# A change to a kernel

A Trainium2 kernel in Tile for eight cores. Each change is traced through the code before it is run; then its result is given, and at the end why.

## The inputs

From the reference program:

~~~python
kernel_name = 'mk_flamingo_gated_d2_seqx_r4_b24d50'
~~~

The reference program's inputs, by name, type and shape, before any split over the cores:

~~~text
x: bfloat16 [8, 112, 1024]
ctx_4096: bfloat16 [8, 375, 1024]
g_xattn: bfloat16 [2]
g_ffn: bfloat16 [2]
L0_xattn_Wq: bfloat16 [1024, 4096]
L0_xattn_Wk: bfloat16 [1024, 1024]
L0_xattn_Wv: bfloat16 [1024, 1024]
L0_xattn_Wo: bfloat16 [4096, 1024]
L0_xattn_q_norm_w: bfloat16 [128]
L0_xattn_k_norm_w: bfloat16 [128]
L0_ffn_weight: bfloat16 [1024, 1024]
L1_xattn_Wq: bfloat16 [1536, 1024]
L1_xattn_Wk: bfloat16 [384, 1024]
L1_xattn_Wv: bfloat16 [384, 1024]
L1_xattn_Wo: bfloat16 [1024, 1536]
L1_ffn_A: bfloat16 [8, 16, 1024]
L1_ffn_B: bfloat16 [8, 1024, 16]
L1_ffn_Wr: bfloat16 [8, 1024]
L1_ffn_br: bfloat16 [8]
~~~

## The kernel

This version passes the check below.

~~~python
import concourse.bass as bass
from concourse import mybir
from concourse.kernels.custom_comms.operand import get_peer_info
from concourse.libnrt import ArmIdentity
from concourse.masks import make_identity
AF = mybir.ActivationFunctionType
ALU = mybir.AluOpType
AX = mybir.AxisListType
BF = mybir.dt.bfloat16
F32 = mybir.dt.float32
L0 = 16
X0 = 128
NQ = 112
NC_ = 375
NKV = NQ + NC_
D = 1024
G0 = 8
HD1 = 96
def input_shard_spec():
    b = ("core_a", "core_b", "hbm")
    return {"x": (b, None, None), "ctx_4096": (b, None, None)}
def _bcast_rows(ap, parts, n, offset=0):
    return bass.AP(tensor=ap.tensor, offset=ap.offset + offset, ap=[[0, parts], [1, n]])
def kernel(tc, ins, outs):
    nc = tc.nc
    x = ins["x"][0]
    ctx = ins["ctx_4096"][0]
    out = outs[0]
    v, s, t, gp, sp = nc.vector, nc.scalar, nc.tensor, nc.gpsimd, nc.sync
    with tc.sbuf_pool(name="const", bufs=1) as cp, \
         tc.sbuf_pool(name="w", bufs=1) as wp, \
         tc.sbuf_pool(name="act", bufs=1) as ap_, \
         tc.sbuf_pool(name="ring", bufs=2) as rp, \
         tc.psum_pool(name="ps", bufs=1) as pp:
        def psum(tag, bufs, shape=(128, 512), dt=F32, name=None):
            return pp.tile(list(shape), dt, tag=tag, bufs=bufs, name=name or tag)
        sched = tc.manual_schedule(engines={mybir.EngineType.PE, mybir.EngineType.DVE, mybir.EngineType.SP, mybir.EngineType.Pool, mybir.EngineType.Activation})
        sched.__enter__()
        sync_dep = mybir.DependencyInfo(mybir.DependencyClass.Sync, mybir.DependencyReason.DATA)
        wq_hist = []
        def wload(out_, in_, lag=3):
            d = gp.dma_start(out=out_, in_=in_)
            if len(wq_hist) >= lag:
                tc.add_manual_dep(d.ins, wq_hist[-lag].ins.name, sync_dep, reason="bound the queued weight traffic")
            wq_hist.append(d)
        RB = 12
        def wtile(shape, name, dt=BF):
            return wp.tile(shape, dt, tag="w0", bufs=RB, name=name)
        xT = ap_.tile([128, 8, NQ], BF, name="xT")
        hT = ap_.tile([128, 8, 512], BF, name="hT")
        xtail = ap_.tile([128, 8, 16], BF, name="xtail")
        sp.dma_start_transpose(out=hT[:, :, 128:496], in_=ctx[0:368, :])
        sp.dma_start_transpose(out=xT[:], in_=x[:, :])
        sp.dma_start_transpose(out=xtail[:], in_=ctx[359:375, :])
        g4 = cp.tile([128, 4], BF, name="g4")
        s.dma_start(out=g4[:, 0:2], in_=_bcast_rows(ins["g_xattn"][:], 128, 2))
        s.dma_start(out=g4[:, 2:4], in_=_bcast_rows(ins["g_ffn"][:], 128, 2))
        qkw = cp.tile([128, 2], BF, name="qkw")
        brb = cp.tile([NQ, 8], BF, name="brb")
        wr = cp.tile([8, D], BF, name="wr")
        wk_src = ins["L0_xattn_Wk"].rearrange("(k p) n -> p k n", p=128)
        wk0 = []
        for c in range(2):
            w_ = wtile([128, 8, 512], "wk0")
            for e in range(2):
                wload(w_[:, :, 256 * e:256 * e + 256], wk_src[:, :, 512 * c + 256 * e:512 * c + 256 * e + 256], lag=8)
            wk0.append(w_)
            if c == 0:
                gp.dma_start(out=qkw[:, 0:1], in_=ins["L0_xattn_q_norm_w"][:].rearrange("(p o) -> p o", o=1))
                gp.dma_start(out=qkw[:, 1:2], in_=ins["L0_xattn_k_norm_w"][:].rearrange("(p o) -> p o", o=1))
        wq_src = ins["L0_xattn_Wq"].rearrange("(k p) n -> p k n", p=128)
        wo_src = ins["L0_xattn_Wo"].rearrange("(c p) n -> p c n", p=128)
        wqs, wos = {}, {}
        def load_wq(g):
            wq = wqs[g] = wtile([128, 8, 512], "wq")
            for e in range(2):
                wload(wq[:, :, 256 * e:256 * e + 256], wq_src[:, :, 512 * g + 256 * e:512 * g + 256 * e + 256])
        def load_wo(g):
            wo = wos[g] = wtile([128, 4, D], "wo")
            for e in range(2):
                wload(wo[:, 2 * e:2 * e + 2, :], wo_src[:, 4 * g + 2 * e:4 * g + 2 * e + 2, :])
        ident = cp.tile([128, 128], BF, name="ident")
        make_identity(nc, ident[:])
        load_wq(0)
        wv0 = []
        wv_src = ins["L0_xattn_Wv"].rearrange("(k p) n -> p k n", p=128)
        for c in range(2):
            w_ = wtile([128, 8, 512], "wv0")
            for e in range(2):
                wload(w_[:, :, 256 * e:256 * e + 256], wv_src[:, :, 512 * c + 256 * e:512 * c + 256 * e + 256])
            wv0.append(w_)
            if c == 0:
                load_wq(1)
                load_wo(0)
        ones_mean = cp.tile([128, 128], BF, name="ones_mean")
        v.memset(ones_mean[:], 1.0 / D)
        ones = cp.tile([128, 128], BF, name="ones")
        v.memset(ones[:], 1.0)
        eps = cp.tile([128, 3], F32, name="eps")
        v.memset(eps[:, 0:1], 1e-5)
        v.memset(eps[:, 1:2], 1e-6)
        v.memset(eps[:, 2:3], 128.0 * 1e-6)
        tg = cp.tile([128, 4], F32, name="tg")
        s.activation(out=tg[:], in_=g4[:], func=AF.Tanh)
        s.preload_act_table_set("natural_log_exp_and_others")
        tg16 = cp.tile([128, 1], F32, name="tg16")
        wqk = cp.tile([128, 1], F32, name="wqk")
        identf = cp.tile([128, 128], F32, name="identf")
        P = [cp.tile([NQ, 4, 512], BF, name=f"P{i}") for i in range(3)]
        for p_ in P:
            v.memset(p_[:, :, 0:L0], 0.0)
            v.memset(p_[:, :, L0 + NKV:512], 0.0)
        v.memset(hT[:, :, 0:L0], 0.0)
        h1 = ap_.tile([128, 8, 128], BF, name="h1")
        v.memset(h1[:, :, 0:L0], 0.0)
        class LayerNorm:
            def mean(self, src, tag):
                mp = psum(tag, 1, name="mp")
                for k in range(8):
                    t.matmul(mp[:, 0:NQ], ones_mean[:], src[:, k, :], start=k == 0, stop=k == 7)
                self.xc = rp.tile([128, 8, NQ], BF, tag="xc", bufs=1, name="xc")
                v.tensor_tensor(out=self.xc[:], in0=src[:], in1=mp[:, 0:NQ].unsqueeze(1).broadcast_to([128, 8, NQ]), op=ALU.subtract)
                self.sq = rp.tile([128, 8, NQ], BF, tag="sq", bufs=1, name="sq")
                s.activation(out=self.sq[:], in_=self.xc[:], func=AF.Square)
            def var(self, tag):
                vp = psum(tag, 1, name="vp")
                for k in range(8):
                    t.matmul(vp[:, 0:NQ], ones_mean[:], self.sq[:, k, :], start=k == 0, stop=k == 7)
                lnv = rp.tile([128, NQ], F32, tag="lnv", bufs=1, name="lnv")
                s.activation(out=lnv[:], in_=vp[:, 0:NQ], func=AF.Ln, bias=eps[:, 0:1])
                self.rstd = rp.tile([128, NQ], F32, tag="rstd", bufs=1, name="rstd")
                s.activation(out=self.rstd[:], in_=lnv[:], func=AF.Exp, scale=-0.5)
            def normed(self, dst):
                v.tensor_tensor(out=dst, in0=self.xc[:], in1=self.rstd[:].unsqueeze(1).broadcast_to([128, 8, NQ]), op=ALU.mult)
        filler = []
        def fill(ns):
            while filler and ns > 0:
                cost, fn = filler.pop(0)
                fn()
                ns -= cost
        KT = ap_.tile([128, 8, 512], BF, tag="kvA", name="KT")
        V0 = ap_.tile([128, 4, D], BF, tag="kvB", name="V0")
        kps, ksqs = {}, {}
        def k_ctx(h):
            kp = kps[h] = psum("sc", 3, name="kp") if h % 5 < 3 else psum("o", 2, name="kp")
            for k in range(8):
                t.matmul(kp[:, NQ:NKV], wk0[h // 4][:, k, 128 * (h % 4):128 * (h % 4) + 128], hT[:, k, X0:L0 + NKV], start=k == 0, stop=k == 7)
        def k_lat(h):
            kp = kps[h]
            for k in range(8):
                t.matmul(kp[:, 0:NQ], wk0[h // 4][:, k, 128 * (h % 4):128 * (h % 4) + 128], hT[:, k, L0:X0], start=k == 0, stop=k == 7)
            ksq = ksqs[h] = rp.tile([128, NKV], BF, tag="ksq", name="ksq")
            s.activation(out=ksq[:], in_=kp[:, 0:NKV], func=AF.Square)
        def k_norm(h):
            kp = kps[h]
            ss = psum(("av", "fl")[h % 2], 1, name="ss")
            t.matmul(ss[:, 0:NKV], ones[:], ksqs[h][:], start=True, stop=True)
            rk = rp.tile([128, NKV], F32, tag="rk", name="rk")
            s.activation(out=rk[:], in_=ss[:, 0:NKV], func=AF.Ln, scale=1.0 / 128.0, bias=eps[:, 1:2])
            s.activation(out=rk[:], in_=rk[:], func=AF.Exp, scale=-0.5)
            v.scalar_tensor_tensor(out=KT[:, h, 0:NKV], in0=kp[:, 0:NKV], scalar=wqk[:], in1=rk[:], op0=ALU.mult, op1=ALU.mult)
        def queue_proj(cost, mm, evac, tag="fl", bufs=1):
            box = []
            def step(k):
                if k == 0:
                    box.append(psum(tag, bufs, name="flp"))
                mm(box[0], k)
                if k == 7:
                    evac(box[0])
            for k in range(8):
                filler.append((cost, lambda k=k: step(k)))
        tok = lambda j: slice(128 * j, min(128 * j + 128, L0 + NKV))
        rows_of = lambda j: min(128, L0 + NKV - 128 * j)
        def q_v0(j, c, tag, bufs):
            rows = rows_of(j)
            def mm(p_, k):
                t.matmul(p_[0:rows, :], hT[:, k, tok(j)], wv0[c][:, k, :], start=k == 0, stop=k == 7)
            def evac(p_):
                if c == 0:
                    v.tensor_copy(out=V0[0:rows, j, 0:512], in_=p_[0:rows, :])
                else:
                    s.copy(out=V0[0:rows, j, 512:1024], in_=p_[0:rows, :])
            queue_proj(263, mm, evac, tag, bufs)
        QTs, rqs, PTs = {}, {}, {}
        qps, qsqs, smx, ATs = {}, {}, {}, {}
        def q_proj(g, half):
            wq = wqs[g]
            if half == 0:
                qps[g] = psum("q", 1, name="qp")
            qp = qps[g]
            for h in (2 * half, 2 * half + 1):
                for k in range(8):
                    t.matmul(qp[:, NQ * h:NQ * h + NQ], wq[:, k, 128 * h:128 * h + 128], hT[:, k, L0:X0], start=k == 0, stop=k == 7)
            if half == 1:
                qsq = qsqs[g] = rp.tile([128, 4 * NQ], BF, tag="qsq", name="qsq")
                s.activation(out=qsq[:], in_=qp[:, 0:4 * NQ], func=AF.Square)
                QT = QTs[g] = rp.tile([128, 4 * NQ], BF, tag="QT", name="QT")
                v.tensor_copy(out=QT[:], in_=qp[:, 0:4 * NQ])
        def q_norm(g):
            qsq = qsqs[g]
            qn = psum("av", 1, name="qn")
            for h in range(4):
                t.matmul(qn[0:NQ, h:h + 1], qsq[:, NQ * h:NQ * h + NQ], ones[:, 0:1], start=True, stop=True)
            lnq = rp.tile([NQ, 4], F32, tag="lnq", name="lnq")
            s.activation(out=lnq[:], in_=qn[0:NQ, 0:4], func=AF.Ln, bias=eps[0:NQ, 2:3])
            rq = rqs[g] = rp.tile([NQ, 4], F32, tag="rq", name="rq")
            s.activation(out=rq[:], in_=lnq[:], func=AF.Exp, scale=-0.5)
        def sm_tiles(key):
            smx[key] = [rp.tile([NQ, 4], F32, tag=n, name=n) for n in ("mx", "nb", "sm", "ri")]
        keys = slice(L0, L0 + NKV)
        def score0(g, h):
            if h == 0:
                sm_tiles(g)
            mx, nb, sm, ri = smx[g]
            Pt, sca = P[g % 3], rqs[g][:, h:h + 1]
            sc = psum("sc", 3, name="sc")
            t.matmul(sc[0:NQ, 0:NKV], QTs[g][:, NQ * h:NQ * h + NQ], KT[:, g, 0:NKV], start=True, stop=True)
            v.tensor_reduce(out=mx[:, h:h + 1], in_=sc[0:NQ, 0:NKV], op=ALU.max, axis=AX.X)
            v.tensor_scalar(out=nb[:, h:h + 1], in0=mx[:, h:h + 1], scalar1=sca, scalar2=-1.0, op0=ALU.mult, op1=ALU.mult)
            s.activation(out=Pt[:, h, keys], in_=sc[0:NQ, 0:NKV], func=AF.Exp, bias=nb[:, h:h + 1], scale=sca, accum_out=sm[:, h:h + 1])
        def norm0(g, h):
            _, _, sm, ri = smx[g]
            Pt = P[g % 3]
            v.reciprocal(out=ri[:, h:h + 1], in_=sm[:, h:h + 1])
            v.tensor_scalar(out=Pt[:, h, keys], in0=Pt[:, h, keys], scalar1=ri[:, h:h + 1], scalar2=None, op0=ALU.mult)
            if h == 3:
                PT = PTs[g] = rp.tile([128, 16, NQ], BF, tag="PT", bufs=2, name="PT")
                sp.dma_start_transpose(out=PT[:], in_=Pt[:].rearrange("p h c -> p (h c)"))
        def attend(g):
            PTv = PTs[g][:].rearrange("p (h j) q -> p j h q", j=4)
            av = psum("av", 1, name="av")
            for j in range(4):
                rows = rows_of(j)
                t.matmul(av[:, 0:4 * NQ].rearrange("p (h q) -> p h q", h=4), V0[0:rows, j, 128 * g:128 * g + 128], PTv[0:rows, j], start=j == 0, stop=j == 3)
            AT = ATs[g] = rp.tile([128, 4 * NQ], BF, tag="AT", name="AT")
            s.copy(out=AT[:], in_=av[:, 0:4 * NQ])
        def o_mm(g, h, n):
            o_ = (oA, oB)[n // 4]
            t.matmul(o_[:, NQ * (n % 4):NQ * (n % 4) + NQ], wos[g][:, h, 128 * n:128 * n + 128], ATs[g][:, NQ * h:NQ * h + NQ],
                     start=(g == 0 and h == 0 and n % 4 == 0), stop=(g == G0 - 1 and h == 3), skip_group_check=True)
        def o_proj(g, half):
            for h in (2 * half, 2 * half + 1):
                for n in range(8):
                    o_mm(g, h, n)
        LAG = 2
        wk1 = wp.tile([128, 8, 384], BF, name="wk1")
        wv1 = wp.tile([128, 8, 384], BF, name="wv1")
        load_wo(1)
        for g in range(2, G0):
            load_wq(g)
            load_wo(g)
        wf = []
        wf_src = ins["L0_ffn_weight"].rearrange("(k p) n -> p k n", p=128)
        for c in range(2):
            w_ = wtile([128, 8, 512], "wf")
            for e in range(2):
                wload(w_[:, :, 256 * e:256 * e + 256], wf_src[:, :, 512 * c + 256 * e:512 * c + 256 * e + 256])
            wf.append(w_)
        gp.dma_start(out=brb[:], in_=_bcast_rows(ins["L1_ffn_br"][:], NQ, 8))
        gp.dma_start(out=wr[:], in_=ins["L1_ffn_Wr"][:, :])
        KT1 = ap_.tile([HD1, 4, NKV], BF, name="KT1")
        V1 = ap_.tile([128, 4, 384], BF, name="V1")
        def q_k1(h, tag="fl", bufs=1):
            def mm(p_, k):
                t.matmul(p_[0:HD1, 0:NC_], wk1[:, k, HD1 * h:HD1 * h + HD1], hT[:, k, X0:L0 + NKV], start=k == 0, stop=k == 7)
            def evac(p_):
                s.copy(out=KT1[:, h, NQ:NKV], in_=p_[0:HD1, 0:NC_])
            queue_proj(193, mm, evac, tag, bufs)
        def q_v1(j, tag="fl", bufs=1):
            rows = rows_of(j)
            def mm(p_, k):
                t.matmul(p_[0:rows, 0:384], hT[:, k, tok(j)], wv1[:, k, :], start=k == 0, stop=k == 7)
            def evac(p_):
                s.copy(out=V1[0:rows, j, :], in_=p_[0:rows, 0:384])
            queue_proj(198, mm, evac, tag, bufs)
        for j in range(4):
            q_v0(j, 0, *(("fl", 1) if j == 2 else ("o", 2)))
        for j in range(4):
            q_v0(j, 1, "fl", 1)
        ln0 = LayerNorm()
        ln0_mean = ln0.mean
        v.tensor_copy(out=hT[:, :, 496:503], in_=xtail[:, :, 9:16])
        k_ctx(0)
        ln0.mean(xT, "q")
        k_ctx(1)
        ln0.var("q")
        ln0.normed(hT[:, :, L0:X0])
        v.tensor_tensor(out=wqk[:], in0=qkw[:, 0:1], in1=qkw[:, 1:2], op=ALU.mult)
        v.tensor_scalar(out=tg16[:], in0=tg[:, 3:4], scalar1=16.0, scalar2=None, op0=ALU.mult)
        for h in range(8):
            if h < 6:
                k_ctx(h + 2)
            k_lat(h)
            if h > 0:
                k_norm(h - 1)
        v.tensor_copy(out=identf[:], in_=ident[:])
        q_proj(0, 0)
        k_norm(7)
        q_proj(0, 1)
        fill(1050)
        q_norm(0)
        fill(1050)
        budget = {0: (1050, 2100), 1: (2100, 1050), 2: (1050, 1050), 3: (1050, 1050), 4: (1050, 1050), 5: (1050, 1050), 6: (772, 772), 7: (772, 772)}
        for g in range(G0):
            if g == 6:
                q_k1(0)
                q_k1(1)
                q_k1(2, "sc", 3)
                q_k1(3, "sc", 3)
                for j in range(1, 4):
                    q_v1(j, "sc", 3)
            score0(g, 0)
            score0(g, 1)
            norm0(g, 0)
            fill(budget[g][0])
            if g < G0 - 1:
                q_proj(g + 1, 0)
            if g >= LAG:
                attend(g - LAG)
            score0(g, 2)
            norm0(g, 1)
            if g < G0 - 1:
                q_proj(g + 1, 1)
            score0(g, 3)
            norm0(g, 2)
            fill(budget[g][1])
            if g == LAG:
                oA = psum("o", 2, name="oA")
                oB = psum("o", 2, name="oB")
            if g >= LAG:
                o_proj(g - LAG, 0)
            if g < G0 - 1:
                q_norm(g + 1)
            norm0(g, 3)
            if g >= LAG:
                o_proj(g - LAG, 1)
            if g == 4:
                sp.dma_start_transpose(out=wk1[:], in_=ins["L1_xattn_Wk"][:, :])
            if g == 5:
                sp.dma_start_transpose(out=wv1[:], in_=ins["L1_xattn_Wv"][:, :])
        attend(G0 - 2)
        fill(8 * 193)
        o_proj(G0 - 2, 0)
        o_proj(G0 - 2, 1)
        attend(G0 - 1)
        fill(8 * 193)
        for p in range(2):
            for h in range(4):
                for n in range(4 * p, 4 * p + 4):
                    o_mm(G0 - 1, h, n)
        wa = wp.tile([128, 8, 144], BF, name="wa")
        sp.dma_start_transpose(out=wa[:, :, 0:128], in_=ins["L1_ffn_A"].rearrange("h r d -> (h r) d"))
        wq1 = []
        for c in range(4):
            w_ = wtile([128, 8, 384], "wq1")
            sp.dma_start_transpose(out=w_[:], in_=ins["L1_xattn_Wq"][384 * c:384 * c + 384, :])
            wq1.append(w_)
        wo1 = []
        for c in range(3):
            w_ = wtile([128, 4, D], "wo1")
            sp.dma_start_transpose(out=w_[:], in_=ins["L1_xattn_Wo"][:, 512 * c:512 * c + 512])
            wo1.append(w_)
        bl = wp.tile([128, 8, 8, 16], BF, name="bl")
        for c in range(8):
            gp.dma_start(out=bl[:, c], in_=ins["L1_ffn_B"][:, 128 * c:128 * c + 128, :].rearrange("h o r -> o h r"))
        x1b = ap_.tile([128, 8, NQ], BF, name="x1b")
        x1f = ap_.tile([128, 8, NQ], F32, name="x1f")
        x2b = ap_.tile([128, 8, NQ], BF, name="x2b")
        x2f = ap_.tile([128, 8, NQ], F32, name="x2f")
        halves = lambda a, b: [(p_[:, 0:4 * NQ].rearrange("p (n q) -> p n q", n=4), slice(4 * i, 4 * i + 4)) for i, p_ in enumerate((a, b))]
        for pv, sl in halves(oA, oB):
            v.scalar_tensor_tensor(out=x1b[:, sl, :], in0=pv, scalar=tg[:, 0:1], in1=xT[:, sl, :], op0=ALU.mult, op1=ALU.add)
        fill(700)
        l1 = LayerNorm()
        l1.mean(x1b, "q")
        for pv, sl in halves(oA, oB):
            v.scalar_tensor_tensor(out=x1f[:, sl, :], in0=pv, scalar=tg[:, 0:1], in1=xT[:, sl, :], op0=ALU.mult, op1=ALU.add)
        fill(1400)
        wrp = psum("av", 1, shape=(128, 8, 8), dt=BF, name="wrp")
        for k in range(8):
            t.transpose(wrp[:, k, :], wr[:, 128 * k:128 * k + 128], ident[0:8, 0:8])
        v.tensor_copy(out=wa[:, :, 128:136], in_=wrp[:])
        fA = psum("o", 2, name="fA")
        fB = psum("o", 2, name="fB")
        def ffn0(n):
            f_ = (fA, fB)[n // 4]
            for k in range(8):
                t.matmul(f_[:, NQ * (n % 4):NQ * (n % 4) + NQ], wf[n // 4][:, k, 128 * (n % 4):128 * (n % 4) + 128], l1.xc[:, k, :], start=k == 0, stop=k == 7)
        ffn0(0)
        ffn0(1)
        ffn0(2)
        l1.var("q")
        rs = rp.tile([128, NQ], F32, name="rs")
        v.tensor_scalar(out=rs[:], in0=l1.rstd[:], scalar1=tg[:, 2:3], scalar2=None, op0=ALU.mult)
        csp = psum("av", 1, name="csp")
        for k in range(8):
            t.matmul(csp[:, 0:136], ones_mean[:], wa[:, k, 0:136], start=k == 0, stop=k == 7)
        wac = wp.tile([128, 8, 136], BF, name="wac")
        v.tensor_tensor(out=wac[:], in0=wa[:, :, 0:136], in1=csp[:, 0:136].unsqueeze(1).broadcast_to([128, 8, 136]), op=ALU.subtract)
        for n in range(3, 8):
            ffn0(n)
        for pv, sl in halves(fA, fB):
            v.tensor_tensor(out=x2f[:, sl, :], in0=pv, in1=rs[:].unsqueeze(1).broadcast_to([128, 4, NQ]), op=ALU.mult)
            v.tensor_tensor(out=x2b[:, sl, :], in0=x2f[:, sl, :], in1=x1f[:, sl, :], op=ALU.add)
            gp.tensor_tensor(out=x2f[:, sl, :], in0=x2f[:, sl, :], in1=x1f[:, sl, :], op=ALU.add)
        fill(900)
        l2 = LayerNorm()
        l2.mean(x2b, "q")
        fill(10000)
        q1ps = {}
        def q1_proj(g, hs):
            if hs[0] == 0:
                q1ps[g] = psum(("fl", "q")[g % 2], 1, name="qp1")
            qp = q1ps[g]
            for h in hs:
                for k in range(8):
                    t.matmul(qp[0:HD1, NQ * h:NQ * h + NQ], wq1[g][:, k, HD1 * h:HD1 * h + HD1], l2.xc[:, k, :], start=k == 0, stop=k == 7)
        def q1_scale(g):
            QT = QTs[8 + g] = rp.tile([128, 4 * NQ], BF, tag="QT", name="QT1")
            v.tensor_tensor(out=QT[0:HD1, :].rearrange("p (h q) -> p h q", h=4), in0=q1ps[g][0:HD1, 0:4 * NQ].rearrange("p (h q) -> p h q", h=4),
                            in1=rs1[0:HD1, :].unsqueeze(1).broadcast_to([HD1, 4, NQ]), op=ALU.mult)
        k1ps = {}
        def k1_lat(h):
            kp = k1ps[h] = psum("av", 1, name="kp1l")
            for k in range(8):
                t.matmul(kp[0:HD1, 0:NQ], wk1[:, k, HD1 * h:HD1 * h + HD1], l2.xc[:, k, :], start=k == 0, stop=k == 7)
        def k1_scale(h):
            v.tensor_tensor(out=KT1[:, h, 0:NQ], in0=k1ps[h][0:HD1, 0:NQ], in1=l2.rstd[0:HD1, :], op=ALU.mult)
        def score1(g, h):
            if h == 0:
                sm_tiles(8 + g)
                PTs[8 + g] = rp.tile([128, 16, NQ], BF, tag="PT", bufs=2, name="PT1")
            mx, nb, sm, ri = smx[8 + g]
            Pt = P[g % 3]
            i = 4 * g + h
            sc = psum("sc", 3, name="sc1") if g == 3 or i % 5 < 3 else psum("o", 2, name="sc1")
            t.matmul(sc[0:NQ, 0:NKV], QTs[8 + g][0:HD1, NQ * h:NQ * h + NQ], KT1[:, g, :], start=True, stop=True)
            v.tensor_reduce(out=nb[:, h:h + 1], in_=sc[0:NQ, 0:NKV], op=ALU.max, axis=AX.X, negate=True)
            s.activation(out=Pt[:, h, keys], in_=sc[0:NQ, 0:NKV], func=AF.Exp, bias=nb[:, h:h + 1], accum_out=sm[:, h:h + 1])
            if h % 2 == 1:
                sp.dma_start_transpose(out=PTs[8 + g][:, 4 * h - 4:4 * h + 4, :], in_=Pt[:, h - 1:h + 1, :].rearrange("p h c -> p (h c)"))
        A1 = ap_.tile([128, 12, NQ], BF, name="A1")
        ats, avs = {}, {}
        def attend1(g, hs=(0, 1, 2, 3)):
            PT = PTs[8 + g]
            if hs[0] == 0:
                avs[g] = psum("av", 1, name="av1")
            av = avs[g]
            for h in hs:
                for j in range(4):
                    rows = rows_of(j)
                    t.matmul(av[0:NQ, HD1 * h:HD1 * h + HD1], PT[0:rows, 4 * h + j, :], V1[0:rows, j, HD1 * g:HD1 * g + HD1], start=j == 0, stop=j == 3)
            if hs[-1] == 3:
                ri, sm = smx[8 + g][3], smx[8 + g][2]
                v.reciprocal(out=ri[:], in_=sm[:])
                at = ats[g] = rp.tile([NQ, 384], BF, tag="at", name="at")
                v.tensor_tensor(out=at[:].rearrange("p (h d) -> p h d", h=4), in0=av[0:NQ, 0:384].rearrange("p (h d) -> p h d", h=4),
                                in1=ri[:].unsqueeze(2).broadcast_to([NQ, 4, HD1]), op=ALU.mult)
        def turn1(g):
            tp = psum(("fl", "q")[g % 2], 1, shape=(128, 3, NQ), dt=BF, name="atp")
            for c in range(3):
                t.transpose(tp[:, c, :], ats[g][:, 128 * c:128 * c + 128], ident[0:NQ, 0:NQ])
            s.copy(out=A1[:, 3 * g:3 * g + 3, :], in_=tp[:])
        x2t = wtile([NQ, D], "x2t", F32)
        def rows2(c):
            tp = psum(("fl", "q")[c], 1, name="tp")
            for k in range(4):
                t.transpose(tp[0:NQ, 128 * k:128 * k + 128], x2f[:, 4 * c + k, :], identf[:])
            s.copy(out=x2t[:, 512 * c:512 * c + 512], in_=tp[0:NQ, :])
        rs1 = rp.tile([128, NQ], F32, name="rs1")
        k1_lat(0)
        q1_proj(0, (0, 1))
        l2.var("q")
        v.tensor_scalar(out=rs1[:], in0=l2.rstd[:], scalar1=float(HD1) ** -0.5, scalar2=None, op0=ALU.mult)
        k1_scale(0)
        q1_proj(0, (2, 3))
        q1_scale(0)
        k1_lat(1)
        k1_scale(1)
        q1_proj(1, (0, 1))
        score1(0, 0)
        q1_proj(1, (2,))
        score1(0, 1)
        q1_proj(1, (3,))
        score1(0, 2)
        q1_scale(1)
        k1_lat(2)
        k1_scale(2)
        score1(0, 3)
        q1_proj(2, (0,))
        score1(1, 0)
        q1_proj(2, (1,))
        score1(1, 1)
        l2.normed(h1[:, :, L0:X0])
        q1_proj(2, (2,))
        score1(1, 2)
        q1_proj(2, (3,))
        q1_scale(2)
        k1_lat(3)
        k1_scale(3)
        score1(1, 3)
        q1_proj(3, (0,))
        score1(2, 0)
        q1_proj(3, (1,))
        score1(2, 1)
        q1_proj(3, (2, 3))
        q1_scale(3)
        vp = psum("av", 1, name="vp1l")
        for k in range(8):
            t.matmul(vp[:, 0:384], h1[:, k, :], wv1[:, k, :], start=k == 0, stop=k == 7)
        s.copy(out=V1[:, 0, :], in_=vp[:, 0:384])
        score1(2, 2)
        rows2(0)
        score1(2, 3)
        attend1(0)
        score1(3, 0)
        rows2(1)
        score1(3, 1)
        turn1(0)
        attend1(1)
        score1(3, 2)
        wb = wp.tile([128, D], BF, name="wb")
        wbp = psum("fl", 1, shape=(128, 1024), dt=BF, name="wbp")
        for c in range(8):
            t.transpose(wbp[:, 128 * c:128 * c + 128], bl[:, c].rearrange("p h r -> p (h r)"), ident[:])
        score1(3, 3)
        turn1(1)
        s.copy(out=wb[:], in_=wbp[:])
        ops = [psum("o", 2, name="o1") for _ in range(2)]
        def o1(c, ks):
            for k in ks:
                t.matmul(ops[c][0:NQ, :], A1[:, k, :], wo1[k // 4][:, k % 4, 512 * c:512 * c + 512], start=k == 0, stop=k == 11)
        o1(0, range(3))
        o1(1, range(3))
        attend1(2)
        o1(0, range(3, 6))
        o1(1, range(3, 6))
        turn1(2)
        attend1(3, (0, 1))
        o1(0, range(6, 9))
        attend1(3, (2, 3))
        o1(1, range(6, 9))
        turn1(3)
        for c in range(2):
            o1(c, range(9, 12))
        x3 = wtile([NQ, D], "x3", F32)
        x3b = wtile([NQ, D], "x3b")
        x3T = wtile([128, 8, NQ], "x3T")
        st = rp.tile([NQ, 2, 6], F32, name="st")
        tbs = [psum("sc", 3, shape=(128, 4, NQ), dt=BF, name="tb") for _ in range(2)]
        for c in range(2):
            sl = slice(512 * c, 512 * c + 512)
            v.scalar_tensor_tensor(out=x3[:, sl], in0=ops[c][0:NQ, :], scalar=tg[0:NQ, 1:2], in1=x2t[:, sl], op0=ALU.mult, op1=ALU.add)
            s.copy(out=x3b[:, sl], in_=x3[:, sl])
        for c in range(2):
            v.bn_stats(out=st[:, c, :], in_=x3[:, 512 * c:512 * c + 512])
        for c in range(2):
            for k in range(4):
                t.transpose(tbs[c][:, k, :], x3b[:, 512 * c + 128 * k:512 * c + 128 * k + 128], ident[0:NQ, 0:NQ])
            (s.copy if c == 0 else v.tensor_copy)(out=x3T[:, 4 * c:4 * c + 4, :], in_=tbs[c][:])
        lo = psum("av", 1, name="lo")
        for k in range(8):
            t.matmul(lo[0:NQ, 0:136], x3T[:, k, :], wac[:, k, :], start=k == 0, stop=k == 7)
        mv = rp.tile([NQ, 2], F32, name="mv")
        v.bn_aggr(out=mv[:], in_=st[:])
        l3 = rp.tile([NQ, 1], F32, name="l3")
        s.activation(out=l3[:], in_=mv[:, 1:2], func=AF.Ln, bias=eps[0:NQ, 0:1])
        r3 = rp.tile([NQ, 1], F32, name="r3")
        s.activation(out=r3[:], in_=l3[:], func=AF.Exp, scale=-0.5)
        lg = rp.tile([NQ, 8], F32, name="lg")
        v.scalar_tensor_tensor(out=lg[:], in0=lo[0:NQ, 128:136], scalar=r3[:], in1=brb[:], op0=ALU.mult, op1=ALU.add)
        lm = rp.tile([NQ, 1], F32, name="lm")
        v.tensor_reduce(out=lm[:], in_=lg[:], op=ALU.max, axis=AX.X, negate=True)
        le = rp.tile([NQ, 8], F32, name="le")
        ls = rp.tile([NQ, 1], F32, name="ls")
        s.activation(out=le[:], in_=lg[:], func=AF.Exp, bias=lm[:], accum_out=ls[:])
        lw = rp.tile([NQ, 8, 16], BF, name="lw")
        v.tensor_tensor(out=lw[:], in0=lo[0:NQ, 0:128].rearrange("p (h r) -> p h r", h=8), in1=le[:].unsqueeze(2).broadcast_to([NQ, 8, 16]), op=ALU.mult)
        lt = psum("fl", 1, shape=(128, NQ), dt=BF, name="lt")
        t.transpose(lt[:], lw[:].rearrange("p h r -> p (h r)"), ident[0:NQ, 0:NQ])
        lT = rp.tile([128, NQ], BF, name="lT")
        v.tensor_copy(out=lT[:], in_=lt[:])
        r16 = rp.tile([NQ, 1], F32, name="r16")
        v.tensor_tensor(out=r16[:], in0=r3[:], in1=tg16[0:NQ, :], op=ALU.mult)
        li = rp.tile([NQ, 1], F32, name="li")
        v.reciprocal(out=li[:], in_=ls[:])
        v.tensor_tensor(out=r16[:], in0=r16[:], in1=li[:], op=ALU.mult)
        res = [wtile([NQ, 512], f"res{c}") for c in range(2)]
        every = [ap_.tile([NQ, 8, 512], BF, tag=("kvA", "kvB")[c], name=f"every{c}") for c in range(2)]
        for c in range(2):
            fo = psum("sc", 3, name="fo")
            sl = slice(512 * c, 512 * c + 512)
            t.matmul(fo[0:NQ, :], lT[:], wb[:, sl], start=True, stop=True)
            v.scalar_tensor_tensor(out=res[c][:], in0=fo[0:NQ, :], scalar=r16[:], in1=x3[:, sl], op0=ALU.mult, op1=ALU.add)
        sched.__exit__(None, None, None)
        with tc.collective(replica_groups=[list(range(8))], shared_outs=[e[:] for e in every], sems=2) as cc:
            for arm in tc.SwitchCoreId([mybir.EngineType.Pool, mybir.EngineType.SP, mybir.EngineType.Activation], n=128):
                r = arm.logical % 8
                chip = {a.logical % 8: a.pa for k in range(8) for a in [ArmIdentity(int(arm) // 8 * 8 + k, n=128)]}
                if r == 0:
                    arrivals = sum(get_peer_info(chip[i], arm.pa).peer_dma_mask.bit_count() for i in range(1, 8))
                    cc.wait_entry_barrier(synchronizes=[])
                    for c in range(2):
                        sp.dma_start(out=out[0, :, 512 * c:512 * c + 512], in_=res[c][:])
                    for c in range(2):
                        cc.wait_inc(cc.sems[c], arrivals, acquire=[every[c][:]])
                    for c in range(2):
                        sl = slice(512 * c, 512 * c + 512)
                        for i in (1, 4):
                            n = slice(i, min(i + 4, 8) if i == 4 else 4)
                            (sp, s)[c].dma_start(out=out[n, :, sl].rearrange("r p f -> p r f"), in_=every[c][:, n, :])
                else:
                    peer = get_peer_info(arm.pa, chip[0])
                    for c in range(2):
                        cc.remote_dma(every[c][:, r, :], res[c][:], remote_sem=cc.sems[c], pid=peer.peer_pid,
                                      routing_id=peer.peer_routing_id, dma_engine_mask=peer.peer_dma_mask)
~~~

## The check

Each version is built for the chip and then run in the instruction-level simulator with its race detector on. The run must end, and the outputs must be finite and agree with the reference within bounds. A version can fail by a data race, a semaphore race, a deadlock, NaN or inf, wrong values, a read of memory that it has not written, or a refusal by the build. The simulator fills memory that was never written with NaN and refuses most reads of bytes that still belong to an earlier tile. Tile gives a tile its slot at its first write; tiles of one tag take their slots in the order in which the code first writes them, while other ready work may be reordered; a deadlock over slots is found when the kernel is built. The race detector takes semaphore waits and drains, with what follows from them, as order. Queue order serves between TensorE's matmuls and transposes, except in the row-tile case below; on another engine it does not order a compute instruction's write after an earlier compute instruction's read, whatever the distance. It also counts as data races, when nothing orders them, two engines on one PSUM bank and 32-partition quadrant, reads included; two matmuls from different row tiles of one tiling mode into one bank and quadrant; and two Pool instructions in which different Q7 cores both read or both write the same 16 partitions, the cores being counted from each operand's start partition. A wait on an engine's compute instruction covers its earlier compute instructions. Most reads of SBUF or PSUM bytes last written under another tensor's name are refused, padding included.

## Change 1, to the kernel above

~~~diff
--- before.py
+++ after.py
@@ -48,13 +48,14 @@
             return wp.tile(shape, dt, tag="w0", bufs=RB, name=name)
         xT = ap_.tile([128, 8, NQ], BF, name="xT")
         hT = ap_.tile([128, 8, 512], BF, name="hT")
-        xtail = ap_.tile([128, 8, 16], BF, name="xtail")
-        sp.dma_start_transpose(out=hT[:, :, 128:496], in_=ctx[0:368, :])
-        sp.dma_start_transpose(out=xT[:], in_=x[:, :])
-        sp.dma_start_transpose(out=xtail[:], in_=ctx[359:375, :])
+        xin = ap_.tile([128, 4, D], BF, tag="kvB", name="xin")
+        crows = [128, 128, NC_ - 256]
+        for j in range(3):
+            sp.dma_start(out=xin[0:crows[j], j, :], in_=ctx[128 * j:128 * j + crows[j], :])
+        sp.dma_start(out=xin[0:NQ, 3, :], in_=x[:, :])
+        ident = cp.tile([128, 128], BF, name="ident")
+        make_identity(nc, ident[:])
         g4 = cp.tile([128, 4], BF, name="g4")
-        s.dma_start(out=g4[:, 0:2], in_=_bcast_rows(ins["g_xattn"][:], 128, 2))
-        s.dma_start(out=g4[:, 2:4], in_=_bcast_rows(ins["g_ffn"][:], 128, 2))
         qkw = cp.tile([128, 2], BF, name="qkw")
         brb = cp.tile([NQ, 8], BF, name="brb")
         wr = cp.tile([8, D], BF, name="wr")
@@ -63,9 +64,14 @@
         for c in range(2):
             w_ = wtile([128, 8, 512], "wk0")
             for e in range(2):
-                wload(w_[:, :, 256 * e:256 * e + 256], wk_src[:, :, 512 * c + 256 * e:512 * c + 256 * e + 256], lag=8)
+                if (c, e) == (0, 0):
+                    s.dma_start(out=w_[:, :, 0:256], in_=wk_src[:, :, 0:256])
+                else:
+                    wload(w_[:, :, 256 * e:256 * e + 256], wk_src[:, :, 512 * c + 256 * e:512 * c + 256 * e + 256], lag=8)
             wk0.append(w_)
             if c == 0:
+                s.dma_start(out=g4[:, 0:2], in_=_bcast_rows(ins["g_xattn"][:], 128, 2))
+                s.dma_start(out=g4[:, 2:4], in_=_bcast_rows(ins["g_ffn"][:], 128, 2))
                 gp.dma_start(out=qkw[:, 0:1], in_=ins["L0_xattn_q_norm_w"][:].rearrange("(p o) -> p o", o=1))
                 gp.dma_start(out=qkw[:, 1:2], in_=ins["L0_xattn_k_norm_w"][:].rearrange("(p o) -> p o", o=1))
         wq_src = ins["L0_xattn_Wq"].rearrange("(k p) n -> p k n", p=128)
@@ -79,8 +85,6 @@
             wo = wos[g] = wtile([128, 4, D], "wo")
             for e in range(2):
                 wload(wo[:, 2 * e:2 * e + 2, :], wo_src[:, 4 * g + 2 * e:4 * g + 2 * e + 2, :])
-        ident = cp.tile([128, 128], BF, name="ident")
-        make_identity(nc, ident[:])
         load_wq(0)
         wv0 = []
         wv_src = ins["L0_xattn_Wv"].rearrange("(k p) n -> p k n", p=128)
@@ -101,8 +105,6 @@
         v.memset(eps[:, 1:2], 1e-6)
         v.memset(eps[:, 2:3], 128.0 * 1e-6)
         tg = cp.tile([128, 4], F32, name="tg")
-        s.activation(out=tg[:], in_=g4[:], func=AF.Tanh)
-        s.preload_act_table_set("natural_log_exp_and_others")
         tg16 = cp.tile([128, 1], F32, name="tg16")
         wqk = cp.tile([128, 1], F32, name="wqk")
         identf = cp.tile([128, 128], F32, name="identf")
@@ -277,19 +279,30 @@
             q_v0(j, 0, *(("fl", 1) if j == 2 else ("o", 2)))
         for j in range(4):
             q_v0(j, 1, "fl", 1)
+        def turn_in(j, rows, dst, tag):
+            tp = psum(tag, 1, shape=(128, 8, rows), dt=BF, name="tin")
+            for k in range(8):
+                t.transpose(tp[:, k, :], xin[0:rows, j, 128 * k:128 * k + 128], ident[0:rows, 0:rows])
+            v.tensor_copy(out=dst[:, 0:4, :], in_=tp[:, 0:4, :])
+            (s.copy if j < 3 else v.tensor_copy)(out=dst[:, 4:8, :], in_=tp[:, 4:8, :])
+        for j in range(3):
+            turn_in(j, crows[j], hT[:, :, X0 + 128 * j:X0 + 128 * j + crows[j]], ("av", "fl", "q")[j])
+        s.activation(out=tg[:], in_=g4[:], func=AF.Tanh)
+        s.preload_act_table_set("natural_log_exp_and_others")
         ln0 = LayerNorm()
-        ln0_mean = ln0.mean
-        v.tensor_copy(out=hT[:, :, 496:503], in_=xtail[:, :, 9:16])
         k_ctx(0)
+        turn_in(3, NQ, xT, "av")
+        k_ctx(1)
         ln0.mean(xT, "q")
-        k_ctx(1)
+        k_ctx(2)
+        k_ctx(3)
         ln0.var("q")
         ln0.normed(hT[:, :, L0:X0])
         v.tensor_tensor(out=wqk[:], in0=qkw[:, 0:1], in1=qkw[:, 1:2], op=ALU.mult)
         v.tensor_scalar(out=tg16[:], in0=tg[:, 3:4], scalar1=16.0, scalar2=None, op0=ALU.mult)
         for h in range(8):
-            if h < 6:
-                k_ctx(h + 2)
+            if h < 4:
+                k_ctx(h + 4)
             k_lat(h)
             if h > 0:
                 k_norm(h - 1)
@@ -321,9 +334,9 @@
             norm0(g, 1)
             if g < G0 - 1:
                 q_proj(g + 1, 1)
+            fill(budget[g][1])
             score0(g, 3)
             norm0(g, 2)
-            fill(budget[g][1])
             if g == LAG:
                 oA = psum("o", 2, name="oA")
                 oB = psum("o", 2, name="oB")
@@ -437,6 +450,8 @@
             t.matmul(sc[0:NQ, 0:NKV], QTs[8 + g][0:HD1, NQ * h:NQ * h + NQ], KT1[:, g, :], start=True, stop=True)
             v.tensor_reduce(out=nb[:, h:h + 1], in_=sc[0:NQ, 0:NKV], op=ALU.max, axis=AX.X, negate=True)
             s.activation(out=Pt[:, h, keys], in_=sc[0:NQ, 0:NKV], func=AF.Exp, bias=nb[:, h:h + 1], accum_out=sm[:, h:h + 1])
+            if h == 1 and g > 0:
+                v.reciprocal(out=smx[7 + g][3][:], in_=smx[7 + g][2][:])
             if h % 2 == 1:
                 sp.dma_start_transpose(out=PTs[8 + g][:, 4 * h - 4:4 * h + 4, :], in_=Pt[:, h - 1:h + 1, :].rearrange("p h c -> p (h c)"))
         A1 = ap_.tile([128, 12, NQ], BF, name="A1")
@@ -452,7 +467,8 @@
                     t.matmul(av[0:NQ, HD1 * h:HD1 * h + HD1], PT[0:rows, 4 * h + j, :], V1[0:rows, j, HD1 * g:HD1 * g + HD1], start=j == 0, stop=j == 3)
             if hs[-1] == 3:
                 ri, sm = smx[8 + g][3], smx[8 + g][2]
-                v.reciprocal(out=ri[:], in_=sm[:])
+                if g == 3:
+                    v.reciprocal(out=ri[:], in_=sm[:])
                 at = ats[g] = rp.tile([NQ, 384], BF, tag="at", name="at")
                 v.tensor_tensor(out=at[:].rearrange("p (h d) -> p h d", h=4), in0=av[0:NQ, 0:384].rearrange("p (h d) -> p h d", h=4),
                                 in1=ri[:].unsqueeze(2).broadcast_to([NQ, 4, HD1]), op=ALU.mult)
@@ -550,14 +566,15 @@
         tbs = [psum("sc", 3, shape=(128, 4, NQ), dt=BF, name="tb") for _ in range(2)]
         for c in range(2):
             sl = slice(512 * c, 512 * c + 512)
-            v.scalar_tensor_tensor(out=x3[:, sl], in0=ops[c][0:NQ, :], scalar=tg[0:NQ, 1:2], in1=x2t[:, sl], op0=ALU.mult, op1=ALU.add)
-            s.copy(out=x3b[:, sl], in_=x3[:, sl])
-        for c in range(2):
-            v.bn_stats(out=st[:, c, :], in_=x3[:, 512 * c:512 * c + 512])
+            v.scalar_tensor_tensor(out=x3b[:, sl], in0=ops[c][0:NQ, :], scalar=tg[0:NQ, 1:2], in1=x2t[:, sl], op0=ALU.mult, op1=ALU.add)
+            s.activation(out=x3[:, sl], in_=ops[c][0:NQ, :], func=AF.Copy, scale=tg[0:NQ, 1:2])
+            gp.tensor_tensor(out=x3[:, sl], in0=x3[:, sl], in1=x2t[:, sl], op=ALU.add)
+        v.bn_stats(out=st[:, 0, :], in_=x3b[:, 0:512])
         for c in range(2):
             for k in range(4):
                 t.transpose(tbs[c][:, k, :], x3b[:, 512 * c + 128 * k:512 * c + 128 * k + 128], ident[0:NQ, 0:NQ])
             (s.copy if c == 0 else v.tensor_copy)(out=x3T[:, 4 * c:4 * c + 4, :], in_=tbs[c][:])
+        v.bn_stats(out=st[:, 1, :], in_=x3b[:, 512:1024])
         lo = psum("av", 1, name="lo")
         for k in range(8):
             t.matmul(lo[0:NQ, 0:136], x3T[:, k, :], wac[:, k, :], start=k == 0, stop=k == 7)
~~~

### Trace

1. Hunks, in the diff's order.
 - Inputs: `hT`, `xT` and `xtail` are no longer filled by transposing DMAs. `xin` (tag `kvB`, 8 KiB per partition) takes rows by plain DMA, and `ident` is built earlier.
 - `wk0`: the first quarter moves to the Activation queue, and the `g4` loads move behind it.
 - `ident` is removed from its old place; the Tanh and the table preload are removed from theirs.
 - `turn_in` is added: PE transposes into PSUM tags `av`, `fl`, `q`, `av`, then copies into `hT` and `xT`.
 - `k_ctx` runs four heads ahead instead of two.
 - The second `fill` of each group moves before `score0(g, 3)`.
 - The `ri` reciprocal for layer 1 moves into `score1`.
 - The tail computes `x3b` directly, `x3` by ScalarE then Pool, and `bn_stats` reads `x3b`.

2. `xin` against `V0` and `every1`, all `kvB` with one slot. `xin` is written first by the SP DMAs. `V0` is first written in the `evac` of `q_v0`, reached at `fill(1050)` after `q_proj(0, 1)`, behind all four `turn_in` calls in code order. The size is 4*1024*2 = 8192 bytes for both, so the pool does not grow. Reads of `xin` are `[0:crows[j]]` and `[0:NQ]`, exactly the rows loaded (128, 128, 119, 112). `V0` is read over `rows_of(j)`, 128 or 119, all written by `evac`. Nothing stale is read.

3. `hT` coverage. Slices are 128:256, 256:384 and 384:503; the memset covers 0:16 and `ln0.normed` 16:128. `tok(3)` is 384:503. All columns read have a writer.

4. Weights and constants. `s.dma_start(out=w_[:, :, 0:256], ...)` supplies the quarter that `wload` no longer does. `wq_hist` is one shorter, and lags stay valid because of `len(wq_hist) >= lag`. `tg` is written by Tanh before `tg16` reads `tg[:, 3:4]`. This closes.

5. PSUM shapes in `turn_in`: (128, 8, 128) bf16 is 2048 bytes, one bank. Two engines copy from one bank, but they are Tile-tracked accesses to one tile and get serialized. For j=2 the shape is (128, 8, 119): `tp[:, k, :]` starts at element 119k, odd for k = 1, 3, 5, 7, with an odd run. The Trainium skill's PSUM page says a 2-byte PE transpose writes slots in aligned word pairs, so odd starts or odd run lengths put elements at the wrong half-words, and an odd count zeroes the half-word after it. On the chip, k=1 would put its first element in the high half of a word and its second in the low half of the same word, where the last element of k=0 sits. So `hT[:, :, 384:503]` would be wrong, if the simulator models this. It is a real fault, but it needs a run to show unless the builder objects.

6. `k_ctx` slots. `kp = kps[h] = psum("sc", 3, name="kp") if h % 5 < 3 else psum("o", 2, name="kp")`. Tags: h=0, 1, 2 take `sc`; 3, 4 take `o`; 5, 6, 7 take `sc`. Before the loop, `k_ctx(0)` to `k_ctx(3)` fill all three `sc` slots and one `o`.
 - h=0: `k_ctx(4)` takes the second `o`. `k_lat(0)` runs. No `k_norm`.
 - h=1: `k_ctx(5)` needs a fourth `sc` tile. Order within the trip is `k_ctx(h + 4)`, `k_lat(h)`, `k_norm(h - 1)`.

7. Who frees an `sc` slot before that first write? `kp0` is last read by `v.scalar_tensor_tensor(out=KT[:, h, 0:NKV], in0=kp[:, 0:NKV], ...)` in `k_norm(0)`. That needs `rk`, which needs `t.matmul(ss[:, 0:NKV], ones[:], ksqs[h][:], ...)`, a PE instruction coded after `k_ctx(5)`. `kp1` and `kp2` are freed still later, by `k_norm(1)` and `k_norm(2)`. No other tile holds `sc` here.

8. Can PE pass over the blocked matmul? `sched = tc.manual_schedule(engines={mybir.EngineType.PE, ...})` names PE and covers this region until `sched.__exit__`. Taken at its name, PE issues in code order. Then `k_ctx(5)` waits for the release of `kp0`, which waits for the `ss` matmul behind it on PE. That is a closed cycle over a slot. If the scheduler did reorder, `k_lat(1)` and `k_norm(0)` could go first and the cycle would open; the manual schedule speaks against that.

9. The same count before the change: `k_ctx(5)` came at h=3, after `k_norm(0)` at h=1 and `k_norm(1)` at h=2. The slot was free. The lookahead of four is what exceeds the five slots: at h=1 heads 0 to 4 are live, and head 5 makes six.

10. Moved fill. Units in `queue_proj` have eight steps. Through g=5, 64 steps run (8+12+12+8+8+8+8), so all `V0` units end there. At g=2 forty steps are done before `oA`, so the four `o`/`fl` units of c=0 are evacuated. In g=6 and 7 only the `fl` units run; `sc` units start in the tail. No slot fault.

11. Reciprocal. `ri` of g-1 is written at `score1(g, 1)`, after all four `sm` columns of g-1. `ri` has two slots: the one for g=2 is written at `score1(3, 1)`, after `attend1(0)` has read the first. For g=3 the reciprocal stays in `attend1`. This holds.

12. Tail. `s.activation(... func=AF.Copy, scale=tg[0:NQ, 1:2])` reads PSUM on ScalarE; the Pool add touches SBUF only, `x3` and `x2t`. `x3b` is written before `bn_stats` and the transposes. `x3` is F32 in place on Pool, each core on its own partitions. Legal and ordered.

13. Weighing. The slot cycle at `k_ctx(5)` is met when the schedule is built, before any simulation. The odd-width transpose would show as wrong values or a refusal only if it is checked. The forecast is a deadlock over the `sc` slots, with wrong values or a builder refusal from the 119-wide transpose second.

Verdict before the run: it deadlocks (chance of passing: 9 in 100).

### Result

The version deadlocked.

~~~text
concourse.bass_interp.DeadlockException: Deadlock detected!
Tile kp_359 (needed by I-360, InstMatmult from kernel.py::149) is waiting for a slot of tag 'sc' of pool 'ps' (bufs=3); all of that tag's slots are held by kp_264, kp_284, kp_306.
Tile wq_195 (needed by I-196, InstDMACopy from kernel.py::42) is waiting for a slot of tag 'w0' of pool 'w' (bufs=12); all of that tag's slots are held by wk0_127, wk0_134, wo_146, wo_180, wo_186, wo_192, wq_137, wq_143, wq_183, wq_189, wv0_140, wv0_149.
If the tiles on a line above must be live at the same time, raise bufs= for their tag or give some of them another tag.
Core 0, ins I-197, InstDMACopy from kernel.py::42 deadlocked waiting for instruction I-196, InstDMACopy from kernel.py::42 to start in instruction I-197
Core 0, ins I-199, InstDMACopy from kernel.py::42 deadlocked waiting for instruction I-197, InstDMACopy from kernel.py::42 to start in instruction I-199
Core 0, ins I-203, InstDMACopy from kernel.py::42 deadlocked waiting for instruction I-202, InstDMACopy from kernels/tile_own_407e97b4c80
~~~

## Trying a fix

Steps 6 to 8 found it: `kp_359` is head 5; `kp_264`, `kp_284`, `kp_306` are heads 0 to 2, holding `sc`. Waiting `wq_195` follows from it. The later lines are cut. The patch puts `k_ctx(h + 4)` behind `k_norm(h - 1)` and gives step 5's odd transpose an even width.

~~~diff
--- before.py
+++ after.py
@@ -50,7 +50,8 @@
         hT = ap_.tile([128, 8, 512], BF, name="hT")
         xin = ap_.tile([128, 4, D], BF, tag="kvB", name="xin")
-        crows = [128, 128, NC_ - 256]
+        crows = [128, 128, 120]
+        cfrom = [0, 128, NC_ - 120]
         for j in range(3):
-            sp.dma_start(out=xin[0:crows[j], j, :], in_=ctx[128 * j:128 * j + crows[j], :])
+            sp.dma_start(out=xin[0:crows[j], j, :], in_=ctx[cfrom[j]:cfrom[j] + crows[j], :])
         sp.dma_start(out=xin[0:NQ, 3, :], in_=x[:, :])
         ident = cp.tile([128, 128], BF, name="ident")
@@ -287,5 +288,5 @@
             (s.copy if j < 3 else v.tensor_copy)(out=dst[:, 4:8, :], in_=tp[:, 4:8, :])
         for j in range(3):
-            turn_in(j, crows[j], hT[:, :, X0 + 128 * j:X0 + 128 * j + crows[j]], ("av", "fl", "q")[j])
+            turn_in(j, crows[j], hT[:, :, X0 + cfrom[j]:X0 + cfrom[j] + crows[j]], ("av", "fl", "q")[j])
         s.activation(out=tg[:], in_=g4[:], func=AF.Tanh)
         s.preload_act_table_set("natural_log_exp_and_others")
@@ -302,9 +303,9 @@
         v.tensor_scalar(out=tg16[:], in0=tg[:, 3:4], scalar1=16.0, scalar2=None, op0=ALU.mult)
         for h in range(8):
-            if h < 4:
-                k_ctx(h + 4)
             k_lat(h)
             if h > 0:
                 k_norm(h - 1)
+            if h < 4:
+                k_ctx(h + 4)
         v.tensor_copy(out=identf[:], in_=ident[:])
         q_proj(0, 0)
~~~

Heads 5, 6 and 7 now each follow the `k_norm` that frees `kp` 0, 1 or 2, so at most three `sc` tiles are live. The last context block takes rows 255 to 374, 120 wide; column 383 of `hT` is written twice with the same value, in an order Tile keeps. Every run is even, and a bank holds 960 of 1024 elements. The remaining risk is a fault in the rewritten tail that the deadlock hid. Chance of passing: 80 in 100.

The patched version passed the check.

The pass confirms that the reordered loop builds and that the tail, which the deadlock hid, agrees with the reference; the patched version was not run on a chip. The patch cures the fault and still issues heads 0 to 3 before the loop. It puts `k_ctx(h + 4)` behind `k_lat(h)` and `k_norm(h - 1)`, so that heads up to `h + 3`, not `h + 4`, are issued before `k_lat(h)`. The 120-wide block, which reloads context row 255, was not tested apart from the loop order, so no run shows that it was needed.

## Why change 1 failed

The deciding rule is the check's slot rule together with the code's order: tiles of one tag are first written in code order, and under `tc.manual_schedule` with PE listed, the `ss` matmul stays behind the blocked matmul of head 5. In the kernel before, `k_ctx(5)` came in trip 3, after `k_norm(0)` and `k_norm(1)`.

On a chip. The build stops while the instructions are being ordered, so no program exists and nothing reaches a chip.

The trace in hindsight. The trace's forecast was right, by the right cause: steps 6 to 9 decided it, and the count of five slots against six heads holds. Step 8 took PE's code order from the name `manual_schedule`; the message bears it out.

Step 2 is false in "reached at `fill(1050)` after `q_proj(0, 1)`": that call runs four steps of cost 263, and `evac` comes at the eighth, in the second `fill(1050)`, after `q_norm(0)`. Its conclusion stands.

Step 5's doubt about the 119-wide transpose is not settled by either result: the first version was never simulated, and the patched version does not have that width. By the Trainium skill's PSUM page, the odd starts 119k do misplace elements on trn2. In the patched version the slots start at 120k and each run has 120 elements, so every pair fills one aligned word.

To carry over. When a change deepens a lookahead over a slotted tag under a manual schedule, list the live tiles at each new first write, and check that the last reader of the tile to be freed, if it runs on the engine that blocks, and whatever that reader needs from that engine are issued there before that write.
